# A change to a kernel

A Trainium2 kernel in Tile. Each change is traced through the code before it is run; then its result is given, and at the end why.

## The inputs

From the reference program:

~~~python
kernel_name = 'mk_rec_standalone_d1_rec_9f20fc'
def setup_inputs(seed: int = 0):
    np.random.seed(seed)
    _w = jnp.asarray
    def _rec_inputs():
        import jax
        import jax.numpy as jnp
        _rk = jax.random.key(seed)
        r_sparse_embedding = -9.29491e-06 + 0.100016 * jax.random.normal(jax.random.fold_in(_rk, 1), (1024, 39, 64), jnp.float32)
        return r_sparse_embedding
    r_sparse_embedding = _rec_inputs()
    def _L0_rec_setup():
        import jax, jax.numpy as jnp
        import numpy as np
        B, F, E = (2048, 39, 64)
        HID = [64, 64, 64]
        def _cin_layer(Xk, X0, W, b):
            O = W.shape[0]
            Hk, Fdim = (Xk.shape[1], X0.shape[1])
            Wr = W.reshape(O, Hk, Fdim)
            return jnp.einsum('bhe,bfe,ohf->boe', Xk, X0, Wr) + b[None, :, None]
        key = jax.random.key(seed)
        ks = jax.random.split(key, 10)
        x = jax.random.normal(ks[0], (B, F, E), dtype=jnp.float32) * 0.1
        in0, in12 = (F * F, F * HID[0])
        W0 = jax.random.normal(ks[1], (HID[0], in0), dtype=jnp.float32) * 0.02
        b0 = jnp.zeros((HID[0],), dtype=jnp.float32)
        W1 = jax.random.normal(ks[2], (HID[1], in12), dtype=jnp.float32) * 0.02
        b1 = jnp.zeros((HID[1],), dtype=jnp.float32)
        W2 = jax.random.normal(ks[3], (HID[2], in12), dtype=jnp.float32) * 0.02
        b2 = jnp.zeros((HID[2],), dtype=jnp.float32)
        fc_w = jax.random.normal(ks[4], (1, sum(HID)), dtype=jnp.float32) * 0.05
        fc_b = jnp.zeros((1,), dtype=jnp.float32)
        return {'sparse_embedding': x, 'W0': W0, 'b0': b0, 'W1': W1, 'b1': b1, 'W2': W2, 'b2': b2, 'fc_w': fc_w, 'fc_b': fc_b}
    _L0_rec_all = _L0_rec_setup()
    _L0_rec_in = {k: v for k, v in _L0_rec_all.items() if k in ('W0', 'b0', 'W1', 'b1', 'W2', 'b2', 'fc_w', 'fc_b', )}
    del _L0_rec_all
    return {
        "r_sparse_embedding": r_sparse_embedding,
        "L0_rec_W0": _L0_rec_in["W0"],
        "L0_rec_b0": _L0_rec_in["b0"],
        "L0_rec_W1": _L0_rec_in["W1"],
        "L0_rec_b1": _L0_rec_in["b1"],
        "L0_rec_W2": _L0_rec_in["W2"],
        "L0_rec_b2": _L0_rec_in["b2"],
        "L0_rec_fc_w": _L0_rec_in["fc_w"],
        "L0_rec_fc_b": _L0_rec_in["fc_b"],
    }
~~~

## The kernel

This version passes the check below.

~~~python
from contextlib import ExitStack
import concourse.bass as bass
import concourse.tile as tile
from concourse import mybir
from concourse._compat import with_exitstack
F32 = mybir.dt.float32
I32 = mybir.dt.int32
AF = mybir.ActivationFunctionType
ALU = mybir.AluOpType
AX = mybir.AxisListType
B, F, E, H = 1024, 39, 64, 64
FH = F * H
FT = F + 1
NG = 3
K = NG * F
NX = 128 - K
NT = 5
STEP = (0, 2, 2, 3, 1)
BASE = (0, 35, 11, 1, 17)
OFFSET = (0, 1, 3, 2, -1)
ONLY = 9
PAIRS = ((0, 1), (0, 2), (3, 1), (3, 2), (0, 4), (3, 4))
NPAIR = len(PAIRS)
SQUARE = 32
NCHUNK = NPAIR + 2
MM = 512
SUB = 1024
BLK = 2048
NA = 10
NQ = NA // 2
NW = 3
NF = F // NW
BB = BLK // E
SB = SUB // E
NBLK = B // BB
NTAB = 3
NY = 3
YB = B // 4
U_STEPS = ((10, -29), (20, -8), (23, -2), (25, -36), (28, 32))
V_STEPS = ((0, -3), (20, 6), (25, 33), (28, -35), (31, -39))
def label(i, row):
    if row < K:
        return (row % F + BASE[i] + STEP[i] * (row // F)) % F
    e = row - K
    if i == NT - 1 and e < ONLY:
        return F
    return 3 * e + (e >= ONLY) + (e > ONLY) + OFFSET[i]
def small_labels(r):
    u = 4 + r + 2 * min(r, 23) + sum(by for at, by in U_STEPS if r >= at)
    return u, u + sum(by for at, by in V_STEPS if r >= at)
def split(labels, taken):
    rows = []
    for row, ab in enumerate(labels):
        key = tuple(sorted(ab))
        if key not in taken:
            taken.add(key)
            rows.append((row, *ab))
    runs = []
    while rows:
        n = 1
        if len(rows) > 1:
            by = [y - x for x, y in zip(rows[0], rows[1])]
            kind = (rows[0][1] == rows[0][2], rows[0][2] == F)
            while (
                n < len(rows)
                and by[0] == 1
                and by[1] > 0
                and by[2] == (0 if kind[1] else by[1])
                and [y - x for x, y in zip(rows[n - 1], rows[n])] == by
                and (rows[n][1] == rows[n][2], rows[n][2] == F) == kind
            ):
                n += 1
        row, p, q = rows[0]
        runs.append((row, n, p, q, by[1] if n > 1 else 1, by[2] if n > 1 else 1))
        rows = rows[n:]
    return runs
_taken = set()
RUNS = [
    split([(label(i, row), label(k, row)) for row in range(128)], _taken) for i, k in PAIRS
]
RUNS.append(split([small_labels(r) for r in range(SQUARE)], _taken))
RUNS.append(split([(small_labels(r)[0], F) for r in range(SQUARE)], _taken))
assert _taken == {(a, b) for a in range(F) for b in range(a, FT)}
assert max(2 * s + b for s, b in zip(STEP, BASE)) <= F
@with_exitstack
def cin_kernel(ctx: ExitStack, tc: tile.TileContext, x, w0t, b0, w1, b1, w2, b2, fc_w, fc_b, out):
    nc = tc.nc
    PSUM = bass.MemoryType.PSUM
    DRAM = bass.MemoryType.DRAM
    const = ctx.enter_context(tc.tile_pool(name="const", bufs=1))
    dram = ctx.enter_context(tc.tile_pool(name="dram", bufs=1, space=DRAM))
    prods = ctx.enter_context(tc.tile_pool(name="prods", bufs=4))
    psum = ctx.enter_context(tc.tile_pool(name="psum", bufs=8, space=PSUM))
    ctx.enter_context(tc.manual_schedule())
    xv = x.rearrange("b f e -> f b e")
    xd = [dram.tile([2 * FT, BLK], F32, name=f"xd{k}") for k in range(NTAB)]
    xh = [dram.tile([F, SUB], F32, name=f"xh{k}") for k in range(2)]
    def bank(name):
        return psum.tile([128, MM], F32, name=name, tag="po")
    def load(n, engine=nc.sync):
        first = n % 2 * FT
        engine.dma_start(
            xd[n // 2 % NTAB][first : first + F].rearrange("f (b e) -> f b e", e=E),
            xv[:, n * BB : (n + 1) * BB, :],
        )
    def gather_rows(dst, table, k):
        nc.gpsimd.indirect_dma_start(
            dst, None, table, bass.IndirectOffsetOnAxis(ap=lists[:, k : k + 1], axis=0)
        )
    def roll(n, tiles=range(NT)):
        for i in tiles:
            k = n % 2 * NT + i
            gather_rows(rt[n % 2][:, i], xd[n // 2 % NTAB][: FT if k < NT else 2 * FT], k)
    def roll_small(n):
        table = xd[n // 2 % NTAB].rearrange("f (t c) -> (f t) c", c=SUB)
        for k, dst in enumerate((ut, vt)):
            gather_rows(dst[n // 2 % 2], table, 2 * NT + k)
    wa = const.tile([128, NCHUNK, 3 * H], F32, name="wa")
    columns = const.tile([128, 3], F32, name="columns")
    v2 = const.tile([128, 128], F32, name="v2")
    v2v = v2.rearrange("p (low s b) -> p low s b", s=2, b=32)
    twice = const.tile([128, H, 2], F32, name="twice")
    b2s = const.tile([H, 1], F32, name="b2s")
    b1s = const.tile([128, 1], F32, name="b1s")
    b0s = const.tile([128, 1], F32, name="b0s")
    fc0s = columns[:, 1:2]
    fcb = const.tile([NY * 32, 1], F32, name="fcb")
    wfin = const.tile([H + F, 1], F32, name="wfin")
    kfin = const.tile([NY * 32, 1], F32, name="kfin")
    lists = const.tile([128, 2 * NT + 2], I32, name="lists")
    rt = [const.tile([128, NT, BLK], F32, name=f"r{k}") for k in range(2)]
    ut = [const.tile([128, SUB], F32, name=f"u{k}") for k in range(2)]
    vt = [const.tile([128, SUB], F32, name=f"v{k}") for k in range(2)]
    ones = const.tile([16, 2, 128], F32, name="ones")
    ones1 = const.tile([16, 2, 128], F32, name="ones1")
    both = const.tile([128, F * FT], F32, name="both")
    pairs = const.tile([128, NCHUNK, 128], F32, name="pairs")
    unit = const.tile([128, 128], F32, name="unit")
    def product(n, c, cols=slice(0, BLK), p=None):
        if p is None:
            p = prods.tile([128, BLK], F32, name="p", tag="p")
        if c < NPAIR:
            i, k = PAIRS[c]
            r = rt[n % 2]
            nc.vector.tensor_tensor(p[:, cols], r[:, i, cols], r[:, k, cols], ALU.mult)
        else:
            nc.vector.tensor_tensor(p[:, 0:SUB], ut[n // 2 % 2], vt[n // 2 % 2], ALU.mult)
        return p
    prep = tc.tile_pool(name="prep", bufs=1)
    with prep as prep:
        w2s = prep.tile([128, FH // 2], F32, name="w2s")
        w1s = prep.tile([128, FH // 2], F32, name="w1s")
        w0s = prep.tile([NW * F, NF * H], F32, name="w0s")
        flat = prep.tile([128, 4, NA, 32], F32, name="flat")
        fcrow = prep.tile([1, 3 * H], F32, name="fcrow")
        fcrow2 = prep.tile([1, 2, H, 2], F32, name="fcrow2")
        fc2 = prep.tile([128, H], F32, name="fc2")
        warm = prep.tile([1, 1], F32, name="warm")
        place = prep.tile([128, 1], I32, name="place")
        apart = prep.tile([128, 128], I32, name="apart")
        shifts = prep.tile([128, 3, NT], F32, name="shifts")
        steps_at = prep.tile([128, 2, 5], F32, name="steps_at")
        steps_by = prep.tile([128, 2, 5], F32, name="steps_by")
        lane = prep.tile([128, 1], I32, name="lane")
        parity = prep.tile([128, 2], I32, name="parity")
        mask = prep.tile([128, 2], F32, name="mask")
        nc.vector.memset(ones, 1.0)
        nc.vector.memset(fc2, 0.0)
        nc.vector.memset(v2, 0.0)
        nc.vector.memset(warm, 0.0)
        nc.vector.memset(wfin[0:H], 1.0)
        nc.sync.dma_start(fcrow, fc_w)
        def load_half(k):
            nc.scalar.dma_start(
                xh[k].rearrange("f (b e) -> b f e", e=E), x[k * SB : (k + 1) * SB]
            )
        nc.scalar.dma_start(w2s, w2.rearrange("o (s n) -> (o s) n", s=2))
        load_half(0)
        nc.scalar.dma_start(w0s, w0t.rearrange("b (s a) h -> (b s) (a h)", s=NW))
        nc.scalar.dma_start(w1s, w1.rearrange("o (s n) -> (o s) n", s=2))
        load_half(1)
        nc.gpsimd.iota(place, pattern=[[0, 1]], base=0, channel_multiplier=1)
        nc.gpsimd.iota(apart, pattern=[[1, 128]], base=0, channel_multiplier=-1)
        nc.scalar.copy(warm, warm)
        nc.scalar.copy(
            pairs.rearrange("p c n -> p (c n)"),
            nc.const_aps.tensor(0.0, (128, NCHUNK * 128), F32),
        )
        pv = [bank("pv") for _ in range(2)]
        pt = [bank("pt") for _ in range(2)] + pv
        idle = bank("idle")
        pw = [bank("pw") for _ in range(2)]
        small = bank("small")
        def spin(n=1, cols=MM // 2):
            for _ in range(n):
                nc.tensor.matmul(
                    idle[:, 0:cols],
                    nc.const_aps.tensor(1.0, (128, 128), F32),
                    nc.const_aps.tensor(1.0, (128, cols), F32),
                    start=True,
                    stop=True,
                )
        spin()
        tmp = prep.tile([128, 16], F32, name="tmp")
        wide = prep.tile([128, 5, NT], F32, name="wide")
        fields_of = prep.tile([128, NT], F32, name="fields_of")
        used = [0]
        def new():
            used[0] += 1
            return tmp[:, used[0] - 1 : used[0]]
        def step(x, at, by, out=None):
            out = new() if out is None else out
            nc.vector.tensor_scalar(out, x, at, by, ALU.is_ge, ALU.mult)
            return out
        def fused(out, x, scalar, y, op0, op1):
            nc.vector.scalar_tensor_tensor(out, x, scalar, y, op0, op1)
        row, j, f0, late, v, extra = (new() for _ in range(6))
        nc.vector.tensor_scalar(parity[:, 1:2], place, 1, None, ALU.bitwise_and)
        nc.gpsimd.tensor_copy(mask[:, 1:2], parity[:, 1:2])
        nc.gpsimd.tensor_scalar(mask[:, 0:1], mask[:, 1:2], -1.0, 1.0, ALU.mult, ALU.add)
        for i in range(NT):
            at = OFFSET[i] - 3 * K + (0 if i < NT - 1 else -F)
            for k, by in enumerate((STEP[i], BASE[i], at)):
                nc.gpsimd.memset(shifts[:, k, i : i + 1], float(by))
        one = ones[0:1, 0, 0:1]
        def double(dst, src):
            for s in range(2):
                nc.gpsimd.tensor_copy(dst[:, :, s], src)
        def turn(dst, row):
            nc.tensor.matmul(dst, row, one, start=True, stop=True)
        def turn_row(h, at, row, k):
            turn(small[h : h + H, at : at + 1], row[:, k * H : k * H + H])
        def turn_twice(at, row, k):
            turn(small[:, at : at + 1], row[:, k].rearrange("p h s -> p (h s)"))
        double(fcrow2[:, 1], fcrow[:, 2 * H : 3 * H])
        double(fcrow2[:, 0], fcrow[:, H : 2 * H])
        for k, series in enumerate((U_STEPS, V_STEPS)):
            for i, (at, by) in enumerate(series):
                nc.gpsimd.memset(steps_at[:, k, i : i + 1], float(at))
                nc.gpsimd.memset(steps_by[:, k, i : i + 1], float(by))
        bothv = both.rearrange("p (a b) -> p a b", b=FT)
        nc.gpsimd.memset(bothv[0:H, :, F], 0.0)
        for h in (0, H):
            turn_row(h, 1, fcrow, 0)
        for at, k in ((0, 1), (6, 0)):
            turn_twice(at, fcrow2, k)
        turn_row(0, 2, fcrow, 2)
        spin(1, MM // 4)
        nc.vector.tensor_copy(row, place)
        step(row, F, 1.0, j)
        step(row, K + ONLY, 1.0, late)
        fused(j, row, 2.0 * F, j, ALU.is_ge, ALU.add)
        fused(v, row, float(K + ONLY + 1), late, ALU.is_ge, ALU.add)
        step(row, K, 1.0, extra)
        fused(f0, j, -float(F), row, ALU.mult, ALU.add)
        fused(v, row, 3.0, v, ALU.mult, ALU.add)
        nc.vector.tensor_scalar(wide[:, 0], shifts[:, 1], f0, None, ALU.add)
        nc.vector.tensor_scalar(wide[:, 3], shifts[:, 2], v, None, ALU.add)
        fused(wide[:, 1], shifts[:, 0], j, wide[:, 0], ALU.mult, ALU.add)
        nc.vector.tensor_scalar(
            wide[:, 3, NT - 1 : NT], wide[:, 3, NT - 1 : NT], late, float(F), ALU.mult, ALU.add
        )
        nc.vector.tensor_scalar(fc2[:, 0::32], mask, small[:, 0:1], None, ALU.mult)
        step(wide[:, 1], F, -float(F), wide[:, 2])
        nc.vector.tensor_tensor(wide[:, 1], wide[:, 1], wide[:, 2], ALU.add)
        nc.vector.tensor_tensor(wide[:, 4], wide[:, 3], wide[:, 1], ALU.subtract)
        fused(fields_of, wide[:, 4], extra, wide[:, 1], ALU.mult, ALU.add)
        nc.vector.tensor_copy(lists[:, 0:NT], fields_of)
        nc.vector.tensor_scalar(lists[:, NT : 2 * NT], fields_of, float(FT), None, ALU.add)
        def fill_ones(k, engine, src):
            engine.dma_start(xd[k][F::FT].rearrange("r (p c) -> p r c", c=128), src)
        fill_ones(0, nc.gpsimd, ones)
        nc.vector.tensor_scalar(unit, apart, 0, None, ALU.is_equal)
        for h in (0, H):
            rows = slice(h, h + H)
            nc.vector.tensor_copy(
                twice[rows], unit[rows, rows].unsqueeze(2).to_broadcast([H, H, 2])
            )
        r, most, seat, far = (new() for _ in range(4))
        both_of = prep.tile([128, 2], F32, name="both_of")
        jumps = prep.tile([128, 2], F32, name="jumps")
        nc.vector.tensor_scalar(lane, place, SQUARE - 1, None, ALU.bitwise_and)
        nc.vector.tensor_copy(r, lane)
        step(row, 32.0, 1.0, seat)
        nc.vector.tensor_scalar(steps_at, steps_at, r, None, ALU.is_le)
        nc.vector.tensor_scalar(most, r, 23.0, 2.0, ALU.min, ALU.mult)
        halves = [slice(0, SUB), slice(SUB, BLK)]
        for k, cols in enumerate(halves):
            for i in range(4):
                gather_rows(rt[0][:, i, cols], xh[k], i)
                if k and i == 1:
                    load(1, nc.gpsimd)
        for k in (1, 0):
            nc.sync.dma_start(xd[0][0:F, halves[k]], xh[k])
        roll(0, (4,))
        blocks = prep.tile([128, 2, 320], F32, name="blocks")
        w2v = w2s.rearrange("p (h f) -> p h f", f=F)
        for k in range(2):
            for u in range(2):
                f0 = u * 19 + k * 10
                nc.tensor.matmul(
                    pv[k][H * u : H * u + H, 0:320],
                    fc2,
                    w2v[:, :, f0 : f0 + 10],
                    start=True,
                    stop=True,
                )
        spin()
        def turn_w0(k):
            n = min(128, NF * H - k * 128)
            nc.tensor.transpose(
                pw[k // 4][0:n, k % 4 * NW * F : (k % 4 + 1) * NW * F],
                w0s[:, k * 128 : k * 128 + n],
                unit[0 : NW * F, 0 : NW * F],
            )
        for k in range(2):
            nc.vector.transpose(
                blocks[:, k].rearrange("p (f h) -> p f h", h=32),
                pv[k][:, 0:320].rearrange("p (h f) -> p f h", f=10),
            )
        nc.vector.tensor_tensor(steps_at, steps_at, steps_by, ALU.mult)
        fused(seat, row, 96.0, seat, ALU.is_ge, ALU.add)
        step(row, 64.0, 2.0 * FT - 1.0, far)
        nc.vector.tensor_reduce(jumps, steps_at, AX.X, ALU.add)
        fused(most, r, 4.0, most, ALU.add, ALU.add)
        column = blocks.rearrange("h k (f j) -> h (k f) j", j=32)[:, :, 0]
        def spread_v2(u, lo, n):
            rows = slice(H * u, H * u + H)
            nc.tensor.matmul(
                pv[u][:, 0:n],
                twice[rows].rearrange("p h s -> p (h s)"),
                column[rows, lo : lo + n],
                start=True,
                stop=True,
            )
        spread_v2(0, 0, 20)
        spread_v2(1, 1, 19)
        for k in range(7):
            turn_w0(k)
        for u, at, low, lo, n in ((0, 0, 1, 0, 20), (1, 0, 1, 20, 12), (1, 12, 0, 0, 7)):
            nc.vector.tensor_tensor(
                v2v[:, low, :, lo : lo + n],
                pv[u][:, at : at + n].unsqueeze(1).to_broadcast([128, 2, n]),
                mask.unsqueeze(2).to_broadcast([128, 2, n]),
                ALU.mult,
            )
        nc.vector.tensor_scalar(v2v[:, 0, :, F - 32], mask, small[:, 6:7], None, ALU.mult)
        both3 = both.rearrange("p (s a b) -> p s a b", s=NW, b=FT)
        for k, n in enumerate((8, 5)):
            for t in range(2):
                m = (n + 1 - t) // 2
                nc.scalar.copy(
                    both3[0:H, :, 8 * k + t : 8 * k + t + 2 * m - 1 : 2, 0:F],
                    pw[k][H * t : H * t + H, 0 : m * NW * F].rearrange(
                        "h (a b s) -> h s a b", b=F, s=NW
                    ),
                )
        nc.vector.tensor_tensor(seat, seat, far, ALU.add)
        nc.vector.tensor_tensor(both_of[:, 0:1], most, jumps[:, 0:1], ALU.add)
        nc.vector.tensor_tensor(both_of[:, 1:2], both_of[:, 0:1], jumps[:, 1:2], ALU.add)
        nc.vector.tensor_scalar(lists[:, 2 * NT :], both_of, 2.0, seat, ALU.mult, ALU.add)
        roll_small(0)
        roll(1)
        for h in (0, H):
            nc.gpsimd.dma_start(b0s[h : h + H], b0.rearrange("(h o) -> h o", o=1))
        nc.gpsimd.dma_start(b1s, b1.rearrange("(h o) -> h o", o=1).to_broadcast([H, 2]))
        nc.gpsimd.dma_start(b2s, b2.rearrange("(h o) -> h o", o=1))
        nc.gpsimd.dma_start(
            fcb, fc_b.rearrange("(p o) -> p o", o=1).to_broadcast([NY * 32, 1])
        )
        fill_ones(2, nc.gpsimd, ones)
        w1v = w1s.rearrange("o (h f) -> o h f", f=F)
        groups = [(k, min(NA * k, F - NA)) for k in range(4)]
        for k, a in groups:
            nc.tensor.matmul(
                pt[k][:, 0 : 32 * NA],
                v2,
                w1v[:, :, a : a + NA],
                start=True,
                stop=True,
            )
        for k, a in groups:
            nc.vector.transpose(
                flat[:, k], pt[k][:, 0 : 32 * NA].rearrange("p (h f) -> p f h", f=NA)
            )
        for k, a in groups:
            new = NA * k - a
            rows = slice(NA * k, a + NA)
            copy = nc.scalar.copy if k < 3 else nc.vector.tensor_copy
            copy(bothv[H:128, rows, 0:32], flat[H:128, k, new:])
            if k > 1:
                first = slice(0, 3) if k == 2 else slice(k, k + 1)
                nc.scalar.copy(
                    bothv[H:128, NA * first.start : rows.stop, 32:FT].rearrange(
                        "h (k a) b -> h k a b", k=first.stop - first.start
                    ),
                    flat[0:H, first, new:, 0 : FT - 32],
                )
        first = [prods.tile([128, BLK], F32, name="p", tag="p") for _ in range(3)]
    def weight_rows(c):
        for at, n, a, b, sa, sb in RUNS[c]:
            out = pairs[:, c, at : at + n]
            def diagonal(p, q, sp, sq):
                at, by = p * FT + q, sp * FT + sq
                return both[:, at : at + by * (n - 1) + 1 : by]
            if b == F or a == b:
                nc.scalar.copy(out, diagonal(a, b, sa, sb))
            else:
                nc.vector.tensor_tensor(
                    out, diagonal(a, b, sa, sb), diagonal(b, a, sb, sa), ALU.add
                )
    def spread(c):
        for n in (SQUARE, 2 * SQUARE):
            nc.scalar.copy(pairs[:, c, n : 2 * n], pairs[:, c, 0:n])
    turned = []
    def weight_turn(c):
        place = len(turned) % 4 * 128
        if not place:
            tr = bank("tr")
        else:
            tr = turned[-1]
        turned.append(tr)
        nc.tensor.transpose(tr[:, place : place + 128], pairs[:, c], unit)
        nc.scalar.copy(wa[:, c, 0 : 2 * H], tr[:, place : place + 2 * H])
        nc.scalar.copy(wa[:, c, 2 * H :], tr[:, place : place + H])
    work = ctx.enter_context(tc.tile_pool(name="work", bufs=2))
    sums = const.tile([H + F, B], F32, name="sums")
    po, g = {}, {}
    def open_block(n):
        if n not in po:
            po[n] = [bank("po") for _ in range(BLK // MM)]
    def multiply(n, c, p, quarters=range(BLK // MM)):
        open_block(n)
        for m in quarters:
            side = m % 2 * H
            nc.tensor.matmul(
                po[n][m],
                wa[:, c, side : side + 2 * H],
                p[:, bass.ts(m, MM)],
                start=n % 2 == 0 and c == 0,
                stop=n % 2 == 1 and c == NPAIR - 1,
            )
    def join(n, p):
        open_block(n + 1)
        def tiles(t, side):
            rows = slice(SQUARE * t, SQUARE * t + SQUARE)
            return rows, po[n + t // 2][2 * t % 4 + side]
        for side in range(2):
            for t in range(4):
                for half in range(2):
                    rows, dst = tiles(t, side)
                    at = (side + half) * H
                    nc.tensor.matmul(
                        dst[half * H : half * H + H],
                        wa[rows, NPAIR, at : at + H],
                        p[rows, bass.ts(side, MM)],
                        start=t >= 2,
                        stop=t < 2 and half == side,
                    )
        for t in range(4):
            for side in range(2):
                rows, dst = tiles(t, side)
                half = (1 - side) * H
                nc.tensor.matmul(
                    dst[half : half + H],
                    wa[rows, NPAIR + 1, H : 2 * H],
                    ut[n // 2 % 2][rows, bass.ts(side, MM)],
                    start=False,
                    stop=t < 2,
                )
    def fields(n):
        g[n] = []
        for m in range(BLK // SUB):
            gt = work.tile([H + F, SUB], F32, name="g", tag="g")
            nc.scalar.copy(gt[H : H + F], rt[n % 2][0:F, 0, bass.ts(m, SUB)])
            g[n].append(gt)
    def finish_bank(n, m, z):
        one, other = slice(m % 2 * H, m % 2 * H + H), slice((m + 1) % 2 * H, (m + 1) % 2 * H + H)
        nc.scalar.activation(z[one], po[n][m][other], AF.Identity, bias=fc0s[other])
        at = bass.ts(m % 2, MM)
        return lambda: nc.vector.scalar_tensor_tensor(
            g[n][m // 2][0:H, at], po[n][m][one], b0s[one], z[one], ALU.add, ALU.mult
        )
    def finish(n):
        z = [work.tile([128, MM], F32, name="z", tag="z") for _ in range(BLK // SUB)]
        then = [finish_bank(n, m, z[m // 2]) for m in range(BLK // MM)]
        for m in range(BLK // MM):
            then[m]()
            if m % 2:
                b_at = n * BB + m // 2 * SB
                nc.vector.tensor_reduce(
                    sums[:, b_at : b_at + SB],
                    g[n][m // 2].rearrange("p (b e) -> p b e", e=E),
                    AX.X,
                    ALU.add,
                )
    def finish_quarter(n, m):
        z = work.tile([128, MM], F32, name="z", tag="z")
        finish_bank(n, m, z)()
        b_at = n * BB + m * MM // E
        nc.vector.tensor_reduce(
            sums[:, b_at : b_at + MM // E],
            g[n][m // 2][:, bass.ts(m % 2, MM)].rearrange("p (b e) -> p b e", e=E),
            AX.X,
            ALU.add,
        )
    def last_weights(pk):
        for low, at, n in ((1, 0, 32), (0, 32, F - 32)):
            nc.tensor.matmul(
                pk[at : at + n, 0:1], v2v[:, low, 0, 0:n], b1s, start=True, stop=True
            )
        fc1 = v2v[:, 0, 0, F - 32 : FT - 32]
        total = pk[0 : NY * 32, 1:2]
        nc.tensor.matmul(total, b1s.to_broadcast([128, NY * 32]), fc1, start=True, stop=False)
        nc.tensor.matmul(
            total, b2s.to_broadcast([H, NY * 32]), columns[0:H, 2:3], start=False, stop=True
        )
        nc.scalar.copy(wfin[H : H + F], pk[0:F, 0:1])
        nc.scalar.activation(kfin, total, AF.Identity, bias=fcb, scale=float(E))
    AHEAD = 4
    TAIL = 2
    steps = []
    for n in range(0, NBLK, 2):
        steps += [(n, c) for c in range(NPAIR + 1)] + [(n + 1, c) for c in range(NPAIR)]
    over = {at: n for at, (n, c) in enumerate(steps) if c == NPAIR - n % 2}
    p = {}
    for k, (n, c) in enumerate(steps[:3]):
        p[n, c] = first[k]
        if k != 1:
            weight_rows(c)
        if not k:
            weight_turn(c)
            spin()
        if k < 2:
            for m in range(2):
                product(n, c, slice(m * MM, (m + 1) * MM), p[n, c])
                if not k and not m:
                    weight_rows(steps[1][1])
        else:
            product(n, c, halves[0], p[n, c])
    nc.scalar.copy(columns[0:H, 1:3], small[0:H, 1:3])
    nc.scalar.copy(fc0s[H:128], small[H:128, 1:2])
    for n, c in steps[:3]:
        product(n, c, halves[1], p[n, c])
    n, c = steps[3]
    weight_rows(c)
    p[n, c] = product(n, c, halves[0])
    product(n, c, halves[1], p[n, c])
    for k, (n, c) in enumerate(steps[:3]):
        multiply(n, c, p[n, c], (0,))
        if k < 2:
            weight_turn(steps[k + 1][1])
        multiply(n, c, p[n, c], (1,))
    for at, (n, c) in enumerate(steps[:-TAIL]):
        if c == 0 and 2 <= n and n + 4 < NBLK:
            load(n + 4)
        quarters = range(BLK // MM)
        if at < 3:
            quarters = quarters[2:]
        if at < NPAIR and at > 1:
            multiply(n, c, p[n, c], quarters[:1])
            weight_turn(steps[at + 1][1])
            quarters = quarters[1:]
            if at == NPAIR - 1:
                multiply(n, c, p[n, c], quarters[:2])
                weight_turn(NPAIR + 1)
                quarters = quarters[2:]
        if c == NPAIR:
            join(n, p.pop((n, c)))
        else:
            multiply(n, c, p.pop((n, c)), quarters)
        if not at:
            fields(0)
            nc.scalar.copy(ones1, ones)
            fill_ones(1, nc.sync, ones1)
            for k in (2, 3):
                load(k)
        if at == NPAIR - 2:
            weight_rows(NPAIR + 1)
            for k in (NPAIR, NPAIR + 1):
                spread(k)
        if at - 1 in over:
            finish(over[at - 1])
            fields(over[at - 1] + 1)
        if at + AHEAD < len(steps):
            n, c = steps[at + AHEAD]
            if at + AHEAD <= NPAIR:
                weight_rows(c)
            p[n, c] = product(n, c)
            if c == NPAIR - 1 and n + 2 < NBLK:
                roll(n + 2)
                if n % 2 == 0:
                    roll_small(n + 2)
                if n < 2:
                    load(n + 4, nc.gpsimd)
    for m in range(BLK // MM):
        for n, c in steps[-TAIL:]:
            multiply(n, c, p[n, c], (m,))
        finish_quarter(NBLK - 1, m)
    last_weights(bank("pk"))
    y = const.tile([NY * 32, YB], F32, name="y")
    yl = const.tile([1, YB], F32, name="yl")
    outv = out.rearrange("(t b) o -> t (b o)", b=YB)
    done = YB - MM // E
    py = bank("py")
    for t in range(NY):
        nc.tensor.matmul(
            py[32 * t : 32 * t + 32, 0:YB],
            wfin.to_broadcast([H + F, 32]),
            sums[:, t * YB : t * YB + YB],
            start=True,
            stop=True,
        )
    nc.scalar.activation(y, py[0 : NY * 32, 0:YB], AF.Identity, bias=kfin)
    nc.sync.dma_start(outv[0:NY], y[0 : NY * 32 : 32])
    for lo, hi in ((0, done), (done, YB)):
        py = bank("py")[0:1, 0 : hi - lo]
        nc.tensor.matmul(
            py, wfin, sums[:, NY * YB + lo : NY * YB + hi], start=True, stop=True
        )
        if hi < YB:
            nc.scalar.activation(yl[:, lo:hi], py, AF.Identity, bias=kfin[0:1])
        else:
            nc.vector.tensor_scalar(yl[:, lo:hi], py, kfin[0:1], None, ALU.add)
    nc.scalar.dma_start(outv[NY : NY + 1], yl)
def kernel(
    r_sparse_embedding,
    L0_rec_W0,
    L0_rec_b0,
    L0_rec_W1,
    L0_rec_b1,
    L0_rec_W2,
    L0_rec_b2,
    L0_rec_fc_w,
    L0_rec_fc_b,
):
    import numpy as np
    import concourse.bacc as bacc
    from concourse.bass_utils import run_bass_kernel_spmd
    ins = {
        "x": r_sparse_embedding,
        "w0t": np.asarray(L0_rec_W0).reshape(H, F, F).transpose(2, 1, 0),
        "b0": L0_rec_b0,
        "w1": L0_rec_W1,
        "b1": L0_rec_b1,
        "w2": L0_rec_W2,
        "b2": L0_rec_b2,
        "fc_w": L0_rec_fc_w,
        "fc_b": L0_rec_fc_b,
    }
    nc = bacc.Bacc("TRN2", target_bir_lowering=False, num_devices=1)
    arrays, args = {}, []
    for name, a in ins.items():
        a = np.ascontiguousarray(a)
        arrays[f"in_{name}"] = a
        args.append(
            nc.dram_tensor(f"in_{name}", a.shape, mybir.dt.from_np(a.dtype), kind="ExternalInput").ap()
        )
    args.append(nc.dram_tensor("out_y", (B, 1), F32, kind="ExternalOutput").ap())
    with tile.TileContext(nc) as tc:
        cin_kernel(tc, *args)
    r = run_bass_kernel_spmd(nc, [arrays], core_ids=[0])
    return r.results[0]["out_y"]
~~~

## The check

Each version is built for the chip and then run in the instruction-level simulator with its race detector on. The run must end, and the outputs must be finite and agree with the reference within bounds. A version can fail by a data race, a semaphore race, a deadlock, NaN or inf, wrong values, a read of memory that it has not written, or a refusal by the build. The simulator fills memory that was never written with NaN and refuses most reads of bytes that still belong to an earlier tile. Tile gives a tile its slot at its first write; tiles of one tag take their slots in the order in which the code first writes them, while other ready work may be reordered; a deadlock over slots is found when the kernel is built.

## Change 1, to the kernel above

~~~diff
--- before.py
+++ after.py
@@ -35,6 +35,9 @@
 NBLK = B // BB
 NTAB = 3
 NY = 3
+TILES = 4
+ROWS = 128 // TILES
+NPART = NBLK // 2
 YB = B // 4
 U_STEPS = ((10, -29), (20, -8), (23, -2), (25, -36), (28, 32))
 V_STEPS = ((0, -3), (20, 6), (25, 33), (28, -35), (31, -39))
@@ -111,6 +114,17 @@
         for i in tiles:
             k = n % 2 * NT + i
             gather_rows(rt[n % 2][:, i], xd[n // 2 % NTAB][: FT if k < NT else 2 * FT], k)
+    def part(t):
+        return rt[t // 2][:, :, t % 2 * SUB : (t % 2 + 1) * SUB]
+    def roll_part(k, t):
+        table = xd[k % NTAB].rearrange("f (t c) -> (f t) c", c=SUB)
+        for i in range(NT):
+            nc.gpsimd.indirect_dma_start(
+                part(t)[:, i],
+                None,
+                table,
+                bass.IndirectOffsetOnAxis(ap=narrow[:, t, i : i + 1], axis=0),
+            )
     def roll_small(n):
         table = xd[n // 2 % NTAB].rearrange("f (t c) -> (f t) c", c=SUB)
         for k, dst in enumerate((ut, vt)):
@@ -128,6 +142,10 @@
     wfin = const.tile([H + F, 1], F32, name="wfin")
     kfin = const.tile([NY * 32, 1], F32, name="kfin")
     lists = const.tile([128, 2 * NT + 2], I32, name="lists")
+    fields_of = const.tile([128, NT], F32, name="fields_of")
+    seat = const.tile([128, 1], F32, name="seat")
+    narrow_of = const.tile([128, TILES, NT], F32, name="narrow_of")
+    narrow = const.tile([128, TILES, NT], I32, name="narrow")
     rt = [const.tile([128, NT, BLK], F32, name=f"r{k}") for k in range(2)]
     ut = [const.tile([128, SUB], F32, name=f"u{k}") for k in range(2)]
     vt = [const.tile([128, SUB], F32, name=f"v{k}") for k in range(2)]
@@ -146,6 +164,38 @@
         else:
             nc.vector.tensor_tensor(p[:, 0:SUB], ut[n // 2 % 2], vt[n // 2 % 2], ALU.mult)
         return p
+    def part_product(t, kind, at):
+        p = prods.tile([128, BLK], F32, name="p", tag="p")
+        r = part(t)
+        if kind == "whole":
+            out = p.rearrange("p (k c) -> p k c", k=2)
+            if at < 2:
+                one = r[:, 3 * at].unsqueeze(1).to_broadcast([128, 2, SUB])
+                nc.vector.tensor_tensor(out, one, r[:, 1:3], ALU.mult)
+            else:
+                one = r[:, 4].unsqueeze(1).to_broadcast([128, 2, SUB])
+                nc.vector.tensor_tensor(out, r[:, 0:4:3], one, ALU.mult)
+            units = [(2 * at + k, side) for k in range(2) for side in range(2)]
+        elif kind == "side":
+            cols = bass.ts(at, MM)
+            shape = [128, 2, 2, MM]
+            nc.vector.tensor_tensor(
+                p.rearrange("p (i k c) -> p i k c", i=2, k=2),
+                r[:, 0:4:3, cols].unsqueeze(2).to_broadcast(shape),
+                r[:, 1:3, cols].unsqueeze(1).to_broadcast(shape),
+                ALU.mult,
+            )
+            units = [(c, at) for c in range(4)]
+        else:
+            shape = [128, 2, 2, MM]
+            nc.vector.tensor_tensor(
+                p.rearrange("p (s i c) -> p i s c", i=2, s=2),
+                r[:, 0:4:3].rearrange("p i (s c) -> p i s c", s=2),
+                r[:, 4].rearrange("p (s c) -> p s c", s=2).unsqueeze(1).to_broadcast(shape),
+                ALU.mult,
+            )
+            units = [(4 + i, side) for side in range(2) for i in range(2)]
+        return p, units
     prep = tc.tile_pool(name="prep", bufs=1)
     with prep as prep:
         w2s = prep.tile([128, FH // 2], F32, name="w2s")
@@ -203,7 +253,6 @@
         spin()
         tmp = prep.tile([128, 16], F32, name="tmp")
         wide = prep.tile([128, 5, NT], F32, name="wide")
-        fields_of = prep.tile([128, NT], F32, name="fields_of")
         used = [0]
         def new():
             used[0] += 1
@@ -276,7 +325,7 @@
             nc.vector.tensor_copy(
                 twice[rows], unit[rows, rows].unsqueeze(2).to_broadcast([H, H, 2])
             )
-        r, most, seat, far = (new() for _ in range(4))
+        r, most, far = (new() for _ in range(3))
         both_of = prep.tile([128, 2], F32, name="both_of")
         jumps = prep.tile([128, 2], F32, name="jumps")
         nc.vector.tensor_scalar(lane, place, SQUARE - 1, None, ALU.bitwise_and)
@@ -345,6 +394,10 @@
                 ALU.mult,
             )
         nc.vector.tensor_scalar(v2v[:, 0, :, F - 32], mask, small[:, 6:7], None, ALU.mult)
+        for t in range(TILES):
+            nc.scalar.copy(narrow_of[0:ROWS, t], fields_of[ROWS * t : ROWS * t + ROWS])
+        for s in range(1, TILES):
+            nc.scalar.copy(narrow_of[ROWS * s : ROWS * s + ROWS], narrow_of[0:ROWS])
         both3 = both.rearrange("p (s a b) -> p s a b", s=NW, b=FT)
         for k, n in enumerate((8, 5)):
             for t in range(2):
@@ -359,6 +412,7 @@
         nc.vector.tensor_tensor(both_of[:, 0:1], most, jumps[:, 0:1], ALU.add)
         nc.vector.tensor_tensor(both_of[:, 1:2], both_of[:, 0:1], jumps[:, 1:2], ALU.add)
         nc.vector.tensor_scalar(lists[:, 2 * NT :], both_of, 2.0, seat, ALU.mult, ALU.add)
+        nc.vector.tensor_scalar(narrow, narrow_of, 2.0, seat, ALU.mult, ALU.add)
         roll_small(0)
         roll(1)
         for h in (0, H):
@@ -424,6 +478,8 @@
         nc.scalar.copy(wa[:, c, 0 : 2 * H], tr[:, place : place + 2 * H])
         nc.scalar.copy(wa[:, c, 2 * H :], tr[:, place : place + H])
     work = ctx.enter_context(tc.tile_pool(name="work", bufs=2))
+    late = ctx.enter_context(tc.tile_pool(name="late", bufs=1))
+    wn = late.tile([128, NPAIR, TILES, 3 * H], F32, name="wn")
     sums = const.tile([H + F, B], F32, name="sums")
     po, g = {}, {}
     def open_block(n):
@@ -468,35 +524,106 @@
                     start=False,
                     stop=t < 2,
                 )
+    def part_weights(t, s):
+        nc.scalar.copy(
+            wn[ROWS * s : ROWS * s + ROWS, :, t], wa[ROWS * t : ROWS * t + ROWS, 0:NPAIR]
+        )
+    opened = set()
+    def open_part(k, side):
+        if (k, side) not in opened:
+            opened.add((k, side))
+            po[2 * k + side] = [bank("po") for _ in range(TILES)]
+            return True
+        return False
+    def part_multiply(k, t, units, p, last):
+        for u, (c, side) in enumerate(units):
+            begin = open_part(k, side)
+            end = last and not any(s == side for _, s in units[u + 1 :]) and last[side]
+            for s in range(TILES):
+                rows = slice(ROWS * s, ROWS * s + ROWS)
+                w = wa[rows, c] if s == t or c == NPAIR else wn[rows, c, t]
+                for half in range(2):
+                    at = ((s + side) % 2 + half) * H
+                    nc.tensor.matmul(
+                        po[2 * k + side][s][half * H : half * H + H],
+                        w[:, at : at + H],
+                        p[rows, bass.ts(u, MM)],
+                        start=begin,
+                        stop=bool(end),
+                    )
+    def part_linear(k):
+        for s in range(TILES):
+            rows = slice(ROWS * s, ROWS * s + ROWS)
+            for side in range(2):
+                half = (1 - (s + side) % 2) * H
+                nc.tensor.matmul(
+                    po[2 * k + side][s][half : half + H],
+                    wa[rows, NPAIR + 1, H : 2 * H],
+                    ut[k % 2][rows, bass.ts(side, MM)],
+                    start=False,
+                    stop=False,
+                )
+    def part_fields(k):
+        for side in range(2):
+            for b in range(2):
+                if side:
+                    gt = work.tile([H + F, SUB], F32, name="g", tag="g")
+                else:
+                    gt = spare[b]
+                g[k, side, b] = gt
+                rows = xd[k % NTAB][b * FT : b * FT + F]
+                nc.sync.dma_start(
+                    gt[H : H + F].rearrange("p (h c) -> p h c", h=2),
+                    rows.rearrange("f (h s c) -> f h s c", s=2, c=MM)[:, :, side],
+                )
+    def part_finish(k, side):
+        z = [work.tile([128, MM], F32, name="z", tag="z") for _ in range(2)]
+        then = [
+            finish_bank(2 * k + side, s, (s + side) % 2, z[s // 2], g[k, side, s // 2], s % 2)
+            for s in range(TILES)
+        ]
+        for do in then:
+            do()
+    def part_sum(k, side, b):
+        at = 2 * k * BB + b * BB
+        nc.vector.tensor_reduce(
+            sums[:, at : at + BB].rearrange("p (h s b) -> p h s b", h=2, s=2)[:, :, side],
+            g[k, side, b].rearrange("p (h b e) -> p h b e", h=2, e=E),
+            AX.X,
+            ALU.add,
+        )
     def fields(n):
         g[n] = []
         for m in range(BLK // SUB):
             gt = work.tile([H + F, SUB], F32, name="g", tag="g")
             nc.scalar.copy(gt[H : H + F], rt[n % 2][0:F, 0, bass.ts(m, SUB)])
             g[n].append(gt)
-    def finish_bank(n, m, z):
-        one, other = slice(m % 2 * H, m % 2 * H + H), slice((m + 1) % 2 * H, (m + 1) % 2 * H + H)
+    def finish_bank(n, m, odd, z, gt, place):
+        one, other = slice(odd * H, odd * H + H), slice(H - odd * H, 2 * H - odd * H)
         nc.scalar.activation(z[one], po[n][m][other], AF.Identity, bias=fc0s[other])
-        at = bass.ts(m % 2, MM)
+        at = bass.ts(place, MM)
         return lambda: nc.vector.scalar_tensor_tensor(
-            g[n][m // 2][0:H, at], po[n][m][one], b0s[one], z[one], ALU.add, ALU.mult
+            gt[0:H, at], po[n][m][one], b0s[one], z[one], ALU.add, ALU.mult
         )
     def finish(n):
         z = [work.tile([128, MM], F32, name="z", tag="z") for _ in range(BLK // SUB)]
-        then = [finish_bank(n, m, z[m // 2]) for m in range(BLK // MM)]
-        for m in range(BLK // MM):
-            then[m]()
-            if m % 2:
-                b_at = n * BB + m // 2 * SB
-                nc.vector.tensor_reduce(
-                    sums[:, b_at : b_at + SB],
-                    g[n][m // 2].rearrange("p (b e) -> p b e", e=E),
-                    AX.X,
-                    ALU.add,
-                )
+        then = [
+            finish_bank(n, m, m % 2, z[m // 2], g[n][m // 2], m % 2) for m in range(BLK // MM)
+        ]
+        for do in then:
+            do()
+    def sum_up(n):
+        for m in range(BLK // SUB):
+            b_at = n * BB + m * SB
+            nc.vector.tensor_reduce(
+                sums[:, b_at : b_at + SB],
+                g[n][m].rearrange("p (b e) -> p b e", e=E),
+                AX.X,
+                ALU.add,
+            )
     def finish_quarter(n, m):
         z = work.tile([128, MM], F32, name="z", tag="z")
-        finish_bank(n, m, z)()
+        finish_bank(n, m, m % 2, z, g[n][m // 2], m % 2)()
         b_at = n * BB + m * MM // E
         nc.vector.tensor_reduce(
             sums[:, b_at : b_at + MM // E],
@@ -519,10 +646,28 @@
         nc.scalar.activation(kfin, total, AF.Identity, bias=fcb, scale=float(E))
     AHEAD = 4
     TAIL = 2
+    def whole_steps(k):
+        n = 2 * k
+        return [(n, c) for c in range(NPAIR + 1)] + [(n + 1, c) for c in range(NPAIR)]
+    def part_steps(k):
+        found = []
+        for t in range(TILES):
+            if t in (0, TILES - 1):
+                if t:
+                    found.append((k, t, "square", 0))
+                found += [(k, t, "side", 0), (k, t, "both", 0), (k, t, "side", 1)]
+            else:
+                found += [(k, t, "whole", at) for at in range(3)]
+        return found
+    WHOLE = (0, NPART - 1)
     steps = []
-    for n in range(0, NBLK, 2):
-        steps += [(n, c) for c in range(NPAIR + 1)] + [(n + 1, c) for c in range(NPAIR)]
-    over = {at: n for at, (n, c) in enumerate(steps) if c == NPAIR - n % 2}
+    for k in range(NPART):
+        steps += whole_steps(k) if k in WHOLE else part_steps(k)
+    over = {at: s[0] for at, s in enumerate(steps) if len(s) == 2 and s[1] == NPAIR - s[0] % 2}
+    spare = [
+        pairs.rearrange("p c n -> p (c n)")[0 : H + F],
+        both[0 : H + F, 0:SUB],
+    ]
     p = {}
     for k, (n, c) in enumerate(steps[:3]):
         p[n, c] = first[k]
@@ -551,9 +696,9 @@
         if k < 2:
             weight_turn(steps[k + 1][1])
         multiply(n, c, p[n, c], (1,))
-    for at, (n, c) in enumerate(steps[:-TAIL]):
-        if c == 0 and 2 <= n and n + 4 < NBLK:
-            load(n + 4)
+    units_of = {}
+    sums_due = []
+    def whole_step(at, n, c):
         quarters = range(BLK // MM)
         if at < 3:
             quarters = quarters[2:]
@@ -579,20 +724,82 @@
             weight_rows(NPAIR + 1)
             for k in (NPAIR, NPAIR + 1):
                 spread(k)
-        if at - 1 in over:
-            finish(over[at - 1])
-            fields(over[at - 1] + 1)
-        if at + AHEAD < len(steps):
-            n, c = steps[at + AHEAD]
-            if at + AHEAD <= NPAIR:
+    def part_step(k, t, kind, which):
+        tile_ = p.pop((k, t, kind, which))
+        if kind == "square":
+            part_multiply(k, t, [(NPAIR, 0), (NPAIR, 1)], tile_, None)
+            part_linear(k)
+        else:
+            last = t == TILES - 1 and kind != "whole"
+            last = last and {0: kind == "both", 1: kind == "side" and which == 1}
+            part_multiply(k, t, units_of.pop((k, t, kind, which)), tile_, last)
+        if t == TILES - 1 and kind == "both":
+            part_finish(k, 0)
+            sums_due.extend((k, 0, b) for b in range(2))
+        if t == TILES - 1 and kind == "side" and which == 1:
+            part_finish(k, 1)
+            sums_due.extend((k, 1, b) for b in range(2))
+    def make(at):
+        step = steps[at]
+        if len(step) == 2:
+            n, c = step
+            if at <= NPAIR:
                 weight_rows(c)
             p[n, c] = product(n, c)
-            if c == NPAIR - 1 and n + 2 < NBLK:
-                roll(n + 2)
+            k = n // 2 + 1
+            if c == NPAIR - 1 and k < NPART:
                 if n % 2 == 0:
-                    roll_small(n + 2)
-                if n < 2:
-                    load(n + 4, nc.gpsimd)
+                    roll_part(k, 0)
+                    roll_small(2 * k)
+                    roll_part(k, 1)
+                else:
+                    roll_part(k, 2)
+                    roll_part(k, 3)
+                load(n + 4, nc.gpsimd)
+            return
+        k, t, kind, which = step
+        if kind == "square":
+            p[step] = product(2 * k, NPAIR)
+            return
+        p[step], units_of[step] = part_product(t, kind, which)
+        done = which == (2 if kind == "whole" else 1) and k + 1 < NPART
+        if done and k + 1 not in WHOLE:
+            roll_part(k + 1, t)
+        elif done and t % 2:
+            roll(2 * k + 2 + t // 2)
+        if done and t == 1:
+            roll_small(2 * k + 2)
+    for at, step in enumerate(steps[:-TAIL]):
+        first_of_part = len(step) == 4 and step[1:] == (0, "side", 0)
+        if first_of_part and step[0] + 2 < NPART:
+            load(2 * step[0] + 4)
+            load(2 * step[0] + 5)
+        if len(step) == 2:
+            whole_step(at, *step)
+        else:
+            part_step(*step)
+        if at in over and over[at] % 2:
+            finish(over[at])
+        if at - 1 in over and not over[at - 1] % 2:
+            n = over[at - 1]
+            finish(n)
+            sum_up(n)
+            fields(n + 1)
+        if at + AHEAD < len(steps):
+            make(at + AHEAD)
+        if at - 1 in over and over[at - 1] % 2:
+            sum_up(over[at - 1])
+        elif sums_due and not (len(step) == 4 and step[1] == TILES - 1):
+            part_sum(*sums_due.pop(0))
+            if not sums_due and len(step) == 2:
+                fields(step[0])
+        if NPAIR < at < 2 * NPAIR + 1:
+            j = at - NPAIR - 1
+            moves = [(t, s) for t in range(TILES) for s in range(TILES) if s != t]
+            for move in moves[2 * j : 2 * j + 2]:
+                part_weights(*move)
+        if len(step) == 4 and step[1:] == (1, "whole", 1):
+            part_fields(step[0])
     for m in range(BLK // MM):
         for n, c in steps[-TAIL:]:
             multiply(n, c, p[n, c], (m,))
~~~

### Trace

1. Hunks in order.
- Constants: TILES=4, ROWS=32, NPART=32//2=16.
- `part`/`roll_part`: gathers of [128, SUB] into quarters of `rt`, through `narrow`.
- Const tiles `fields_of` and `seat` (moved), `narrow_of` and `narrow` (new).
- `part_product`: DVE products into tag "p".
- Prep: `fields_of` and `seat` leave `prep`; ACT copies fill `narrow_of`; DVE writes `narrow`.
- Pool `late` with `wn` [128,6,4,192].
- `part_weights`, `open_part`, `part_multiply`, `part_linear`, `part_fields`, `part_finish`, `part_sum`: PSUM tag "po", tags "g" and "z", and `pairs`/`both` reused as g tiles.
- `finish_bank` takes explicit arguments; `sum_up` is split from `finish`.
- Steps: parts 0 and 15 whole, parts 1..14 by quarters; the main loop is rewritten.

2. Names. `late` is first a `new()` column, then the pool; its last column use is in prep. `step` becomes the loop variable after the helper's last call. `tmp` holds 6+3=9 of 16 columns. These rebindings do no harm.

3. Space. The const tiles are about 125,000 B with the 256 B of new ones, prods 32,768, work 12,288, `wn` 6·4·192·4=18,432: about 188,500 B. The usable part is about 208 KiB (212,992 B), so it fits. `prep` (about 24 KB) closes before `work` and `late` open.

4. Index list. `narrow_of[0:32, t]` gets `fields_of[32t:32t+32]`, then is copied to groups s=1..3. `seat` after adding `far` is 0, 1, 80, 81. `narrow` = 2·label + seat. The table `(f t) c` has 160 rows, row = (parity·40+field)·2+half, so s selects batch quarter s. The maximum is 2·39+81=159, inside. `narrow` is written after `seat, seat, far`; `fields_of` is finished earlier.

5. Is `part_product` consistent with its units? "whole" at=0 gives r0·r1, r0·r2 (c 0,1); at=1 r3·r1, r3·r2 (c 2,3); at=2 r0·r4, r3·r4 (c 4,5). u=2k+side is column k·1024+side·512: right. "side" order (i k c) gives c=2i+k: right. "both" order (s i c) gives u=2·side+i, and units list side first: right. These match `PAIRS`. Are the operands legal? Each has at most three free dimensions ([6144,2],[0,2],[1,512], for example). The Trainium skill's page on DVE scalar operands calls the tensor-tensor layout three 3-D patterns, and its SBUF page holds the partition apart as channels (`num_active_channels`), so three fit.

6. Weights. Tile t's labels are at `wa` rows 32t; for group s they must lie at rows 32s. `part_weights` copies all 12 pairs s≠t, two per step at at=7..12; `weight_turn(NPAIR+1)` came at at=5, so `wa` is complete. The first reader is step 13. Entry s==t of `wn` is unwritten, and `w = wa[rows, c] if s == t or c == NPAIR` never reads it. The square chunk is spread over all groups.

7. PSUM groups. Does each bank get exactly one start per half? `open_part` returns True only for the first unit of a side, and that unit starts both halves of all four banks; halves are partitions 0-63 and 64-127, different quadrants, so one start leaves the other's bits alone. Side 0 opens in step 0 of a part, side 1 in step 1 at (4,1). Stops: t=3 "both" stops side 0 at u=1, (5,0), as no later unit has side 0; the final "side",1 stops side 1 at u=3. Both come after square and linear.

Row tiles: the Trainium skill's PSUM page warns that different row tiles cannot write one bank at once. Row group s writes only `po[2k+side][s]`, so row tiles never share a bank.

Halves: at=((s+side)%2+half)·64 agrees with `odd=(s+side)%2` in `part_finish`; linear uses half 1-odd, as in `join`.

8. Slots. Eight banks: side 0 of part k+1 needs side 0 of part k, read by `part_finish(k, 0)` at index 11; side 1 opens at index 1 of the next part, after `part_finish(k, 1)` at index 12. At the seam, `finish(1)` is issued at at=12, before step 14 opens side 1. Tag "p": step at pops before `make(at+4)`, four live. No cycle appears.

9. Tag "g" has two slots. Part 1: `fields(1)` tiles are summed at at=13, `part_fields(1)` comes at index 4 (at=17). Part k+1: sums_due holds four entries, popped at indices 0,1,2,3 (t=3 steps are barred), and `part_fields` follows at index 4. Part 15: the fourth pop at index 3 empties the list and `fields(30)` runs then. The spares: `pairs` flattens to exactly 1024 columns; `both` has 1560. Their last readers are `weight_turn(NPAIR+1)` at at=5 and the weight rows at at=4, long before at=17.

10. `rt` overwrites. `roll_part(1,0)` and `(1,1)` follow product (0,5) at at=1, with `fields(0)` read at at=0. `roll_part(1,2)` and `(1,3)` come at at=8; does `fields(1)` read `rt[1]` first? over[6]=0, so it is issued at at=7: yes. Middle: part k+1's tile t is rolled after tile t's last product. Last: `roll(30)` after t=1, `roll(31)` after t=3, and nothing rolls later, so `fields(30)` and `fields(31)` see their blocks.

11. Tables. Loads 2,3 and `fill_ones(1)` are at at=0, before the roll at at=1; loads 4,5 at at=1 and 8. Part k loads 2k+4 and 2k+5 into xd[(k+2)%3], last read by part k-1's fields (for k=1 by `roll(1)` in prep). k=13 loads 30 and 31; k=14 nothing. `ut[(k+1)%2]` is refilled in part k, after part k-1's linear term.

12. Sums. g column (h c) of side, b is batch b·32+h·16+side·8+c//64; `part_sum` writes (h s b) at side from 2k·32+b·32: the same batches. `part_fields` slices the table `(h s c)` identically. All parts 1..14 contribute both sides; 0, 30 and 31 keep the old form.

13. Forecast: no step left a fault open. The riskiest new access is the three-free-dimension broadcast product, closed by the 3-D operand layout; next the reuse of `pairs`/`both`, closed by the sums at indices 0..3 before `part_fields`. A pass is expected, with a little doubt about builder rules on the broadcast patterns.

Verdict before the run: it passes the check (chance of passing: 83 in 100).

### Result

The version passed the check. It also gave the right result on a Trainium2 chip.

## Why change 1 passed

A near version read memory that it had not written, or went out of bounds:

~~~text
RuntimeError: Attempt to read data for sbuf tensor narrow_87 (id: 20) accessed memory that's uninitialized
~~~

From that version to this one:

~~~diff
--- before.py
+++ after.py
@@ -395,4 +395,8 @@
             )
         nc.vector.tensor_scalar(v2v[:, 0, :, F - 32], mask, small[:, 6:7], None, ALU.mult)
+        for t in range(TILES):
+            nc.scalar.copy(narrow_of[0:ROWS, t], fields_of[ROWS * t : ROWS * t + ROWS])
+        for s in range(1, TILES):
+            nc.scalar.copy(narrow_of[ROWS * s : ROWS * s + ROWS], narrow_of[0:ROWS])
         both3 = both.rearrange("p (s a b) -> p s a b", s=NW, b=FT)
         for k, n in enumerate((8, 5)):
@@ -409,4 +413,5 @@
         nc.vector.tensor_tensor(both_of[:, 1:2], both_of[:, 0:1], jumps[:, 1:2], ALU.add)
         nc.vector.tensor_scalar(lists[:, 2 * NT :], both_of, 2.0, seat, ALU.mult, ALU.add)
+        nc.vector.tensor_scalar(narrow, narrow_of, 2.0, seat, ALU.mult, ALU.add)
         roll_small(0)
         roll(1)
@@ -524,10 +529,4 @@
             wn[ROWS * s : ROWS * s + ROWS, :, t], wa[ROWS * t : ROWS * t + ROWS, 0:NPAIR]
         )
-    def part_lists():
-        for t in range(TILES):
-            nc.scalar.copy(narrow_of[0:ROWS, t], fields_of[ROWS * t : ROWS * t + ROWS])
-        for s in range(1, TILES):
-            nc.scalar.copy(narrow_of[ROWS * s : ROWS * s + ROWS], narrow_of[0:ROWS])
-        nc.vector.tensor_scalar(narrow, narrow_of, 2.0, seat, ALU.mult, ALU.add)
     opened = set()
     def open_part(k, side):
@@ -726,5 +725,4 @@
             for k in (NPAIR, NPAIR + 1):
                 spread(k)
-            part_lists()
     def part_step(k, t, kind, which):
         tile_ = p.pop((k, t, kind, which))
~~~

The easiest place to break is the order in which `narrow` is filled and first read. In this version `nc.vector.tensor_scalar(narrow, narrow_of, 2.0, seat, ALU.mult, ALU.add)` stands in the prep block, after the copies into `narrow_of` and the add that finishes `seat`. The first reader is `roll_part(1, 0)`: `make(5)` handles step (0, 5), where `c == NPAIR - 1`, and the main loop calls it at `at` = 1, because `AHEAD` = 4.

The near version filled the list in `part_lists()`, called under `if at == NPAIR - 2`, that is at `at` = 4. Two gathers for each of five tiles (`roll_part(1, 0)` and `roll_part(1, 1)`) therefore came three trips before the write. Tile orders conflicting accesses as the code writes them, so no semaphore could place a later write before an earlier read.

The message names `narrow_87` as uninitialized. It does not name the reader; the first gather through `narrow[:, t, i : i + 1]` is the likely one. The deciding rule comes from the check: memory must be written before it is read. No run of the near version on a chip is shown.

The trace in hindsight. The forecast was right. Step 4 carries the deciding fact, that `narrow` is written in prep after `seat`, and step 10 dates the first `roll_part` at at=1. The trace never joins the two: no step says that `narrow` is complete before that gather, which is exactly the order the near version broke. Step 13 instead ranks the broadcast product as riskiest. The list "0, 30 and 31" in step 12 should read blocks 0, 1, 30 and 31. The chip's right result settles the builder doubt of step 13 over the three-free-dimension products, and the row-tile question of step 7 for this run. No step rested on left-out lines.

To carry over. When a change adds an index list for gathers that a look-ahead loop issues, compute the trip at which the first gather is emitted and check that the list's last write is emitted earlier in the code.
